# Software-pipelining the last attention pass: each node pair's normalisation and expert-gate tail is moved into the next pair's aggregation on Vector, Scalar and Tensor

A Trainium2 kernel in raw Bass, reviewed for correctness before it was run.

## The reference

~~~python
import numpy as np
import jax
import jax.numpy as jnp
def _softmax(x, axis=-1):
    return jax.nn.softmax(x, axis=axis)
def _gelu(x):
    return jax.nn.gelu(x, approximate=True)
def _silu(x):
    return jax.nn.silu(x)
def _sigmoid(x):
    return jax.nn.sigmoid(x)
def _layernorm(x, axis=-1, eps=1e-05):
    m = jnp.mean(x, axis=axis, keepdims=True)
    v = jnp.var(x, axis=axis, keepdims=True)
    return (x - m) / jnp.sqrt(v + eps)
def _scatter_add(tgt, idx, src, axis=0):
    return tgt.at[idx].add(src)
def _segment_sum(src, seg, n):
    return jax.ops.segment_sum(src, seg, n)
kernel_name = 'mk_gps_d1_gnn_r8_f77bd2'
def setup_inputs(seed: int=0):
    np.random.seed(seed)
    _w = jnp.asarray
    def _rec_inputs():
        import jax
        import jax.numpy as jnp
        _gk = jax.random.key(seed)
        x = -0.0003713 + 1 * jax.random.normal(jax.random.fold_in(_gk, 1), (6250, 256), jnp.float32)
        _s = jax.random.randint(jax.random.fold_in(_gk, 2), (50000,), 0, 6250, jnp.int32)
        _d = jax.random.randint(jax.random.fold_in(_gk, 3), (50000,), 0, 6250, jnp.int32)
        _loop = jnp.arange(6250, dtype=jnp.int32)
        src = jnp.concatenate([_s, _d, _loop])
        dst = jnp.concatenate([_d, _s, _loop])
        _o = jnp.argsort(dst, stable=True)
        src = src[_o]
        dst = dst[_o]
        return (x, src, dst)
    x, src, dst = _rec_inputs()
    def _L0_gnn_setup():
        import jax, jax.numpy as jnp
        import numpy as np
        N = 6250
        DEG = 16
        E = N * DEG
        F = 256
        H = 8
        DH = 32
        ALPHA = 0.2
        key = jax.random.key(seed)
        ks = jax.random.split(key, 6)
        h = jax.random.normal(ks[0], (N, F), jnp.float32)
        lim_w = 1.414 * np.sqrt(6.0 / (F + DH))
        W = jax.random.uniform(ks[1], (H, F, DH), jnp.float32, -lim_w, lim_w)
        bW = jnp.zeros((H, DH), jnp.float32)
        lim_a = 1.414 * np.sqrt(6.0 / (2 * DH + 1))
        a_src = jax.random.uniform(ks[2], (H, DH), jnp.float32, -lim_a, lim_a)
        a_dst = jax.random.uniform(ks[3], (H, DH), jnp.float32, -lim_a, lim_a)
        a_bias = jnp.zeros((H,), jnp.float32)
        src = jax.random.randint(ks[4], (E,), 0, N, dtype=jnp.int32)
        dst = jnp.repeat(jnp.arange(N, dtype=jnp.int32), DEG)
        return {'h': h, 'W': W, 'bW': bW, 'a_src': a_src, 'a_dst': a_dst, 'a_bias': a_bias, 'src': src, 'dst': dst}
    _L0_gnn_all = _L0_gnn_setup()
    _L0_gnn_in = {k: v for k, v in _L0_gnn_all.items() if k in ('W', 'bW', 'a_src', 'a_dst', 'a_bias')}
    del _L0_gnn_all
    def _L0_mix_setup():
        import jax, jax.numpy as jnp
        import numpy as np
        import math
        EMBED = 256
        HEADS = 4
        HEAD_DIM = EMBED // HEADS
        OUT_DIM = 256
        LN_EPS = 1e-05
        def _qkv_init(key):
            spread = math.sqrt(3.0 / EMBED)
            gain, delta = (0.01, 0.01)
            w = jax.random.uniform(key, (EMBED, EMBED), minval=-spread, maxval=spread) * gain
            return w + delta * jnp.eye(EMBED, dtype=w.dtype)
        def _layer_norm(x, g, b):
            mu = jnp.mean(x, axis=-1, keepdims=True)
            var = jnp.mean(jnp.square(x - mu), axis=-1, keepdims=True)
            return (x - mu) * jax.lax.rsqrt(var + LN_EPS) * g + b
        def _split_heads(x, B, S):
            return x.reshape(B, S, HEADS, HEAD_DIM).transpose(0, 2, 1, 3)
        key = jax.random.key(seed)
        ks = jax.random.split(key, 6)
        seq = jax.random.normal(ks[0], (4, 1024, EMBED), dtype=jnp.float32)
        wq = _qkv_init(ks[1])
        wk = _qkv_init(ks[2])
        wv = _qkv_init(ks[3])
        bound = 1.0 / math.sqrt(EMBED)
        wo = jax.random.uniform(ks[4], (OUT_DIM, EMBED), minval=-bound, maxval=bound)
        bo = jax.random.uniform(ks[5], (OUT_DIM,), minval=-bound, maxval=bound)
        ln_k_g = jnp.ones((HEAD_DIM,), jnp.float32)
        ln_k_b = jnp.zeros((HEAD_DIM,), jnp.float32)
        ln_v_g = jnp.ones((HEAD_DIM,), jnp.float32)
        ln_v_b = jnp.zeros((HEAD_DIM,), jnp.float32)
        return {'seq': seq, 'wq': wq, 'wk': wk, 'wv': wv, 'wo': wo, 'bo': bo, 'ln_k_g': ln_k_g, 'ln_k_b': ln_k_b, 'ln_v_g': ln_v_g, 'ln_v_b': ln_v_b}
    _L0_mix_all = _L0_mix_setup()
    _L0_mix_in = {k: v for k, v in _L0_mix_all.items() if k in ('wq', 'wk', 'wv', 'wo', 'bo', 'ln_k_g', 'ln_k_b', 'ln_v_g', 'ln_v_b')}
    del _L0_mix_all
    def _L0_ffn_setup():
        import jax, jax.numpy as jnp
        import numpy as np
        TOP_K = 2
        key = jax.random.key(seed)
        ks = jax.random.split(key, 4)
        B, L, D, H, E = (8, 512, 256, 1024, 8)
        s = 0.02
        return {'x': jax.random.normal(ks[0], (B, L, D), jnp.float32), 'Wg': jax.random.normal(ks[1], (D, E), jnp.float32) * s, 'bg': jnp.zeros((E,), jnp.float32), 'W1': jax.random.normal(ks[2], (E, D, H), jnp.float32) * s, 'b1': jnp.zeros((E, H), jnp.float32), 'W2': jax.random.normal(ks[3], (E, H, D), jnp.float32) * s, 'b2': jnp.zeros((E, D), jnp.float32)}
    _L0_ffn_all = _L0_ffn_setup()
    _L0_ffn_in = {k: v for k, v in _L0_ffn_all.items() if k in ('Wg', 'bg', 'W1', 'b1', 'W2', 'b2')}
    del _L0_ffn_all
    return {'x': x, 'src': src, 'dst': dst, 'L0_gnn_W': _L0_gnn_in['W'], 'L0_gnn_bW': _L0_gnn_in['bW'], 'L0_gnn_a_src': _L0_gnn_in['a_src'], 'L0_gnn_a_dst': _L0_gnn_in['a_dst'], 'L0_gnn_a_bias': _L0_gnn_in['a_bias'], 'L0_mix_wq': _L0_mix_in['wq'], 'L0_mix_wk': _L0_mix_in['wk'], 'L0_mix_wv': _L0_mix_in['wv'], 'L0_mix_wo': _L0_mix_in['wo'], 'L0_mix_bo': _L0_mix_in['bo'], 'L0_mix_ln_k_g': _L0_mix_in['ln_k_g'], 'L0_mix_ln_k_b': _L0_mix_in['ln_k_b'], 'L0_mix_ln_v_g': _L0_mix_in['ln_v_g'], 'L0_mix_ln_v_b': _L0_mix_in['ln_v_b'], 'L0_ffn_Wg': _L0_ffn_in['Wg'], 'L0_ffn_bg': _L0_ffn_in['bg'], 'L0_ffn_W1': _L0_ffn_in['W1'], 'L0_ffn_b1': _L0_ffn_in['b1'], 'L0_ffn_W2': _L0_ffn_in['W2'], 'L0_ffn_b2': _L0_ffn_in['b2']}
def reference(x, src, dst, L0_gnn_W, L0_gnn_bW, L0_gnn_a_src, L0_gnn_a_dst, L0_gnn_a_bias, L0_mix_wq, L0_mix_wk, L0_mix_wv, L0_mix_wo, L0_mix_bo, L0_mix_ln_k_g, L0_mix_ln_k_b, L0_mix_ln_v_g, L0_mix_ln_v_b, L0_ffn_Wg, L0_ffn_bg, L0_ffn_W1, L0_ffn_b1, L0_ffn_W2, L0_ffn_b2):
    import jax
    import jax.numpy as jnp
    def _L0_gnn_ref(h, W, bW, a_src, a_dst, a_bias, src, dst):
        import jax, jax.numpy as jnp
        import numpy as np
        N = 6250
        DEG = 16
        E = N * DEG
        F = 256
        H = 8
        DH = 32
        ALPHA = 0.2
        Wh = jnp.einsum('nf,hfd->nhd', h, W) + bW
        s1 = jnp.einsum('nhd,hd->nh', Wh, a_src)
        s2 = jnp.einsum('nhd,hd->nh', Wh, a_dst)
        e = jax.nn.leaky_relu(s1[src] + s2[dst] + a_bias, ALPHA)
        m = jax.ops.segment_max(e, dst, num_segments=N)
        ex = jnp.exp(e - m[dst])
        denom = jax.ops.segment_sum(ex, dst, num_segments=N)
        attn = ex / denom[dst]
        hp = jax.ops.segment_sum(attn[:, :, None] * Wh[src], dst, num_segments=N)
        return hp.reshape(N, H * DH)
    def _L0_mix_ref(seq, wq, wk, wv, wo, bo, ln_k_g, ln_k_b, ln_v_g, ln_v_b):
        import jax, jax.numpy as jnp
        import numpy as np
        import math
        EMBED = 256
        HEADS = 4
        HEAD_DIM = EMBED // HEADS
        OUT_DIM = 256
        LN_EPS = 1e-05
        def _qkv_init(key):
            spread = math.sqrt(3.0 / EMBED)
            gain, delta = (0.01, 0.01)
            w = jax.random.uniform(key, (EMBED, EMBED), minval=-spread, maxval=spread) * gain
            return w + delta * jnp.eye(EMBED, dtype=w.dtype)
        def _layer_norm(x, g, b):
            mu = jnp.mean(x, axis=-1, keepdims=True)
            var = jnp.mean(jnp.square(x - mu), axis=-1, keepdims=True)
            return (x - mu) * jax.lax.rsqrt(var + LN_EPS) * g + b
        def _split_heads(x, B, S):
            return x.reshape(B, S, HEADS, HEAD_DIM).transpose(0, 2, 1, 3)
        B, S, _ = seq.shape
        q = _split_heads(seq @ wq.T, B, S)
        k = _split_heads(seq @ wk.T, B, S)
        v = _split_heads(seq @ wv.T, B, S)
        k = _layer_norm(k, ln_k_g, ln_k_b)
        v = _layer_norm(v, ln_v_g, ln_v_b)
        kv = jnp.einsum('bhsd,bhse->bhde', k, v) / S
        ga = jnp.einsum('bhsd,bhde->bhse', q, kv)
        ga = ga.transpose(0, 2, 1, 3).reshape(B, S, EMBED)
        return ga @ wo.T + bo
    def _L0_ffn_ref(x, Wg, bg, W1, b1, W2, b2):
        import jax, jax.numpy as jnp
        import numpy as np
        TOP_K = 2
        B, L, D = x.shape
        E = W1.shape[0]
        xf = x.reshape(-1, D)
        gate_logits = xf @ Wg + bg
        top_w, top_i = jax.lax.top_k(gate_logits, TOP_K)
        top_w = jax.nn.softmax(top_w, axis=-1)
        w_dense = jnp.sum(jax.nn.one_hot(top_i, E, dtype=xf.dtype) * top_w[..., None], axis=1)
        out = jnp.zeros_like(xf)
        for e in range(E):
            h = jax.nn.gelu(xf @ W1[e] + b1[e], approximate=False)
            out = out + w_dense[:, e:e + 1] * (h @ W2[e] + b2[e])
        return out.reshape(B, L, D)
    xn = _layernorm(x, axis=-1)
    x = x + _L0_gnn_ref(xn, L0_gnn_W, L0_gnn_bW, L0_gnn_a_src, L0_gnn_a_dst, L0_gnn_a_bias, src, dst) + _L0_mix_ref(xn[None], L0_mix_wq, L0_mix_wk, L0_mix_wv, L0_mix_wo, L0_mix_bo, L0_mix_ln_k_g, L0_mix_ln_k_b, L0_mix_ln_v_g, L0_mix_ln_v_b)[0]
    x = x + _L0_ffn_ref(_layernorm(x, axis=-1)[None], L0_ffn_Wg, L0_ffn_bg, L0_ffn_W1, L0_ffn_b1, L0_ffn_W2, L0_ffn_b2)[0]
    return x
_drawn_inputs = setup_inputs
def setup_inputs(seed=0):
    import zlib
    import numpy as np
    out = dict(_drawn_inputs(seed))
    spreads = {'L0_gnn_bW': (0.0, 0.1),
     'L0_gnn_a_bias': (0.0, 0.747),
     'L0_mix_ln_k_g': (1.0, 0.6),
     'L0_mix_ln_k_b': (0.0, 0.8),
     'L0_mix_ln_v_g': (1.0, 0.6),
     'L0_mix_ln_v_b': (0.0, 0.8),
     'L0_ffn_bg': (0.0, 0.312),
     'L0_ffn_b1': (0.0, 0.48),
     'L0_ffn_b2': (0.0, 0.358)}
    factors = {'L0_mix_wq': 8.0, 'L0_mix_wk': 8.0, 'L0_mix_wv': 8.0, 'L0_mix_wo': 8.0, 'L0_mix_bo': 4.518}
    for name, (base, spread) in spreads.items():
        noise = np.random.default_rng([zlib.crc32(name.encode()), seed]).standard_normal(out[name].shape)
        drawn = base * np.exp(spread * noise) if base else spread * noise
        out[name] = jnp.asarray(drawn.astype(out[name].dtype))
    for name, factor in factors.items():
        out[name] = (out[name] * factor).astype(out[name].dtype)
    return out
~~~

## The kernel before

This version passed the check below.

Parts that the change does not touch are left out, as marked.

~~~python
from contextlib import ExitStack
import concourse.bass as bass
from concourse import mybir
F32 = mybir.dt.float32
BF16 = mybir.dt.bfloat16
I32 = mybir.dt.int32
ALU = mybir.AluOpType
ACT = mybir.ActivationFunctionType
AX = mybir.AxisListType
MAXOP = bass.bass_isa.ReduceOp.max
P = 128
N = 6250
D = 256
KD = D // P
NT = 50
NP = NT * P
NPAIR = NT // 2
H, DH = 8, 32
ROW = D + H
WCOL = D + 2 * H
MH, MD = 4, 64
E_REAL = 2 * 50000 + N
EC = 832
EP = EC * P
HC = 32
NHIST = EC // (2 * HC)
WIN = 24
SG = 2
NG = WIN // SG
WSTEP, WLEN = 16, 40
NWROW = (EP - WLEN) // WSTEP + 1
WT = 10
NBUCK = 64
BT = 512 // NBUCK
NE, HID = 8, 1024
XROW = D + NE + 1
NOWHERE = 1 << 20
SPLIT = 9
FC = HID // P
TT = 256
XT = 58
TAIL = N - (N // P) * P
TAIL_T = N // P
EPS = 1e-5
ALPHA = 0.2
LOW, LOWER = -1e29, -1e30
assert NPAIR * 2 == NT and E_REAL <= EP and EC == NHIST * 2 * HC and TAIL_T == NT - 2
class Chain:
# ... lines 49 to 53 left out
    def wait(self, upto=None):
        self.eng.wait_ge(self.sem, self.base + (self.n if upto is None else upto))
    def link(self, ins):
        self.step(ins)
        self.wait()
    def at(self, base):
        self.base, self.n = base, 0
def gps_layer(nc, x, src, dst, dst_next, gW, gbW, gas, gad, gab, wkvT, wq, woT, bo, lng, lnb,
              Wg, bg, W1, b1, W2, b2, out):
    ctx = ExitStack()
    def sb(name, shape, dt=F32):
        return ctx.enter_context(nc.sbuf_tensor(name, shape, dt))
    def sem(name):
        return ctx.enter_context(nc.semaphore(name))
    def dram(name, shape, dt=F32):
        return nc.dram_tensor(name, shape, dt, kind="Internal").ap()
    with ctx:
# ... lines 71 to 187 left out
        msk, pos, m01_ = carve(shared, dict(start=0, sizes=[2 * NT * NE, NT * NE, NT * NE // 2]))
        logit = sb("logit", [P, NT, NE])[:, :, :]
        baseg = sb("baseg", [P, 2, D])[:, :, :]
        xn2s = sb("xn2s", [P, 2, D])[:, :, :]
# ... lines 192 to 205 left out
        b1s = b1s.rearrange("p (s c) -> p s c", s=2)
        b2s = b2s.rearrange("p (s n) -> p s n", s=2)
        xs_s = xs_s.rearrange("p (a d) -> p a d", a=2)
        xTe = xTe.rearrange("p (b k n) -> p b k n", b=2, k=KD)
        hT = hT.rearrange("p (c n) -> p c n", c=FC)
        ysb = shared[:, 0:2 * D].rearrange("p (a d) -> p a d", a=2)
        bank = [ctx.enter_context(nc.psum_tensor(f"bank{i}", [P, 512], F32)) for i in range(8)]
        S = {}
        for name in """consts pool_step pool_khat dve_step dve_end passed act_step weights_in edges_in
            order_seen order_red order_known sort_in next_in sort_step sort_free sort_key sort_ps cur_in sort_placed sort_sent sorted
            hist_oh hist_used deg_ready rowp_ps ohd_ready cnt_ps cnt_used rank_ready ord_stored ord_in win_done
            mx_ready mx_done whs_free bases_free var_ready rstd_ready xn_ready tp_ready xT_ready wh_ps wh_ready
            s2_ready s2_sent s2_free s2_in kv_ps sq_ready kvar_ready krs_ready kn_ready khat_ready kv_done kvd_ready t1_ps t1_ready
            mix_ps mix_ready mw_in mxs_ready base_ps base_ready tables_ready lwin_ready lwin_in idx_step
            x_ready x_win_in x_idx_ready x_pass x_done l_ready basei_ready g_blank slots_filled
            y_step lg_done v2_ready r2_ready xn2_ready xn2_copied tp2_ready xTr_ready lg_ps x1_sent
            m01_ready pre_ps gap_ready gexp_ready slot_ready bounds_ready xs_blank xs_done xs_in xte_ps xte_ready
            h_ps h_ready y_ps y_ready ys_done ys_free""".split():
            S[name] = sem(name)
        for pass_ in ("x", "l"):
            for name in "f_in ex_in f_ready ex_ready accf_ready acc_ps unit".split():
                S[pass_, name] = sem(f"{pass_}_{name}")
            for name in "idxs_ready gath_in prod".split():
                S[pass_, name] = [sem(f"{pass_}_{name}_a"), sem(f"{pass_}_{name}_b")]
        for name in """wh_stored base_stored baseg_in ew_in ew_used""".split():
            S[name] = [sem(name + "_a"), sem(name + "_b")]
        def apart(eng):
            eng.sem_inc(S["passed"], 1)
        block = ctx.enter_context(nc.Block())
        NLOAD = 15
        unit_bound = NPAIR * (EP // WIN)
        @block.sync
        def _(sp):
            sp.dma_start(bcol, dst.rearrange("(p j) -> p j", j=EC)).then_inc(S["edges_in"], 16)
            sp.dma_start(dnext, dst_next.rearrange("(p j) -> p j", j=EC)).then_inc(S["edges_in"], 16)
            w = lambda o, i: sp.dma_start(o, i).then_inc(S["weights_in"], 16)
            w(wcat[:, :, 0:D], gW.rearrange("(k p) c -> p k c", p=P))
            w(avec[:, 0, :], gas.partition_broadcast(P))
# ... lines 244 to 250 left out
            w(wg_s[:, :, :], Wg.rearrange("(k p) c -> p k c", p=P))
            w(bg_b[:, :], bg.partition_broadcast(P))
            for i in range(4):
                lo, hi = NT * i // 4, NT * (i + 1) // 4
# ... lines 255 to 259 left out
            for i in range(XT // 2):
                sp.dma_start(xs_tab[i * 2 * TT:(i + 1) * 2 * TT, :].rearrange("(a p) c -> p a c", p=P),
                             blank[:, :].unsqueeze(1).to_broadcast([P, 2 * TT // P, XROW])).then_inc(S["xs_blank"], 16)
            sp.wait_ge(S["order_known"], 1)
            unsorted = sp.value_load(falls[0:1, 0:1], min_val=0, max_val=1)
            with sp.If(unsorted > 0):
                sp.dma_start(srcc, src.rearrange("(p j) -> p j", j=EC)).then_inc(S["sort_in"], 16)
                sp.dma_start(dstc, dst.rearrange("(p j) -> p j", j=EC)).then_inc(S["sort_in"], 16)
# ... lines 268 to 300 left out
        def _(pool):
            def gather(o, table, index):
                return pool.indirect_dma_start(out=o, out_offset=None, in_=table,
                                               in_offset=bass.IndirectOffsetOnAxis(ap=index, axis=0))
            def scatter(table, index, i, **more):
                return pool.indirect_dma_start(out=table, out_offset=bass.IndirectOffsetOnAxis(ap=index, axis=0),
                                               in_=i, in_offset=None, **more)
# ... lines 308 to 412 left out
            with pool.Fori(0, NPAIR) as i:
# ... lines 414 to 418 left out
                for b in range(2):
                    gather(baseg[:, b, :], base_tab, basei[:, b:b + 1]).then_inc(S["baseg_in"][b], 16)
            def x1_out(lo, hi):
                for t in range(lo, hi):
                    scatter(out, ordn[:, t, 0:1], x_all[:, t, :], bounds_check=N - 1, oob_is_err=False).then_inc(S["x1_sent"], 16)
            pool.wait_ge(S["lg_done"], 1)
            x1_out(0, NT // 3)
            pool.wait_ge(S["slot_ready"], 1)
            pool.wait_ge(S["xs_blank"], 16 * (XT // 2))
            for t in range(NT):
                for j in range(2):
                    scatter(xs_tab, sloti[:, j, t:t + 1], xrow_all[:, t, :],
                            bounds_check=XT * TT - 1, oob_is_err=False).then_inc(S["xs_done"], 16)
            pool.wait_ge(S["xs_done"], 16 * 2 * NT)
            ntile = pool.value_load(ebnd[0:1, 1, NE - 1:NE], min_val=1, max_val=XT - 1)
            pool.sem_inc(S["ys_free"], 1)
            pool.sem_inc(S["slots_filled"], 1)
            x1_out(NT // 3, NT)
            pool.wait_ge(S["x1_sent"], 16 * NT)
            with pool.Fori(0, ntile) as i:
                pool.wait_ge(S["y_ready"], i + 2)
                apart(pool)
                for a in range(2):
                    scatter(out, metao[:, a, NE:NE + 1].bitcast(I32), ysb[:, a, :], bounds_check=N - 1, oob_is_err=False,
                            compute_op=ALU.add).then_inc(S["ys_done"], 16)
                pool.wait_ge(S["ys_done"], i * 32 + 32)
                pool.sem_inc(S["ys_free"], 1)
        @block.scalar
        def _(act):
# ... lines 448 to 450 left out
            root(rs[:, :, 1], rs[:, :, 0], S["rstd_ready"])
            def evacuate(i, first=False):
                act.wait_ge(S["tp_ready"], i + 1)
                if not first:
                    act.wait_ge(S["kv_ps"], i * 2)
                pair = bank[5][:, :].rearrange("p (k n) -> p k n", k=KD)
                nc.scalar.copy(xTs, pair).then_inc(S["xT_ready"], 1)
                nc.scalar.copy(xT_all[:, :, bass.ds(i * (2 * P), 2 * P)], pair).then_inc(S["xT_ready"], 1)
            def spreads(i, more=True):
                for b in range(2):
                    act.wait_ge(S["kv_ps"], i * 2 + (b + 1))
# ... lines 462 to 466 left out
                root(kvr[:, 1, :, :], kvr[:, 0, :, :], S["krs_ready"])
            evacuate(0, True)
            spreads(0)
            with act.Fori(1, NPAIR - 1) as i:
                evacuate(i)
                spreads(i)
            evacuate(NPAIR - 1)
            spreads(NPAIR - 1, False)
            with act.Fori(0, NPAIR) as i:
                act.wait_ge(S["base_ps"], i + 1)
                nc.scalar.copy(mxs, xT_all[:, :, bass.ds(i * (2 * P), 2 * P)]).then_inc(S["mxs_ready"], 1)
            def exponentials(p, u, b):
                act.wait_ge(S[p, "f_in"], u * 2 + (b + 1))
                nc.scalar.activation(es[:, 3, :], es[:, 2, :], ACT.Exp).then_inc(S[p, "f_ready"], 1)
                act.wait_ge(S[p, "ex_in"], u * 2 + (b + 1))
                nc.scalar.activation(ez[:, :, :], ez[:, :, :], ACT.Exp).then_inc(S[p, "ex_ready"], 1)
            act.wait_ge(S["tables_ready"], 1)
            nx = act.value_load(nextra[0:1, 0:1], min_val=0, max_val=EP // WIN)
            with act.If(nx > 0):
                with act.Fori(0, nx) as w:
                    act.wait_ge(S["x_ready"], w + 1)
                    apart(act)
                    lo = act.value_load(ctl[0:1, 0:1], min_val=0, max_val=unit_bound)
                    npr = act.value_load(ctl[0:1, 3:4], min_val=1, max_val=NPAIR)
                    with act.Fori(0, npr) as i:
                        for b in range(2):
                            exponentials("x", i + lo, b)
                    act.wait_ge(S["x_done"], w + 1)
                    apart(act)
            act.wait_ge(S["l_ready"], 1)
            with act.Fori(0, NPAIR) as i:
                for b in range(2):
                    exponentials("l", i, b)
                act.wait_ge(S["v2_ready"], i + 1)
                root(rs[:, :, 1], rs[:, :, 0], S["r2_ready"])
                act.wait_ge(S["xn2_ready"], i + 1)
                nc.scalar.copy(xrow_all[:, bass.ds(i * 2, 2), 0:D], xn2s).then_inc(S["xn2_copied"], 1)
                act.wait_ge(S["tp2_ready"], i + 1)
                nc.scalar.copy(xTr, bank[5][:, :].rearrange("p (k n) -> p k n", k=KD)).then_inc(S["xTr_ready"], 1)
            act.wait_ge(S["gap_ready"], 1)
            nc.scalar.activation(small[:, 3, :], small[:, 2, :], ACT.Exp).then_inc(S["gexp_ready"], 1)
            def weights(e, s):
                ew = lambda o, i: act.dma_start(o, i).then_inc(S["ew_in"][s], 16)
                ew(w1s[:, s, :, :], W1[bass.ds(e * D, D), :].rearrange("(k p) f -> p k f", p=P))
                ew(w2s[:, s, :, :], W2[bass.ds(e * HID, HID), :].rearrange("(c p) n -> p c n", p=P))
                ew(b1s[:, s, :], b1[bass.ds(e * P, P), :])
                ew(b2s[:, s, :], b2[bass.ds(e, 1), :].to_broadcast([P, D]))
            act.sem_inc(S["h_ready"], 4)
            act.wait_ge(S["slot_ready"], 1)
            weights(0, 0)
            weights(1, 1)
            def expert(ep, s):
                lo = act.value_load(ebnd[0:1, 0, bass.ds(ep * 2 + s, 1)], min_val=0, max_val=XT - 2)
                hi = act.value_load(ebnd[0:1, 1, bass.ds(ep * 2 + s, 1)], min_val=1, max_val=XT - 1)
                act.wait_ge(S["ew_in"][s], ep * 64 + 64)
# ... lines 522 to 534 left out
        def _(v):
# ... lines 536 to 547 left out
            with v.Fori(0, NHIST) as i:
                for a in range(2):
                    v.wait_ge(S["hist_used"], i * 2 + (a + 1))
                    cols = bass.ds(i * (2 * HC) + a * HC, HC)
                    tt(oh_b[:, a], bcol[:, cols].unsqueeze(2).to_broadcast([P, HC, P]),
                       iota_i[:, :].unsqueeze(1).to_broadcast([P, HC, P]), ALU.is_equal)
                    tt(oh_a[:, a], acol[:, cols].unsqueeze(2).to_broadcast([P, HC, NT]),
                       iota_i[:, 0:NT].unsqueeze(1).to_broadcast([P, HC, NT]), ALU.is_equal).then_inc(S["hist_oh"], 1)
            v.wait_ge(S["hist_used"], 2 * NHIST + 3)
            ch.link(copy(deg[:, :], bank[0][:, 0:NT]))
# ... lines 558 to 641 left out
            def x_rows(i):
                return lambda b: x_all[:, bass.ds(i * 2 + b, 1), :].rearrange("p o d -> p (o d)")
            def first_phase(i, now=True, ahead=True):
                if ahead:
                    for b in range(2):
# ... lines 647 to 691 left out
                if now:
                    v.wait_ge(S["krs_ready"], i + 1)
                    v.wait_ge(S["kv_done"], i + 1)
                    for b in range(2):
                        tt(kvs[:, b, :].rearrange("p (h d) -> p h d", d=MD), bank[2 + b][:, :].rearrange("p (h d) -> p h d", d=MD),
                           kvr[:, 1, b, :].unsqueeze(2).to_broadcast([P, 8, MD]), ALU.mult).then_inc(S["kn_ready"], 1)
            first_phase(-1, now=False)
            start, per = ch.base + ch.n, 11
# ... lines 700 to 754 left out
            with v.Fori(SPLIT, NPAIR - 1) as i:
                ch.at(i * per + (start - SPLIT * per))
                first_phase(i)
            ch.at(start + (NPAIR - 1 - SPLIT) * per)
            first_phase(NPAIR - 1, ahead=False)
            v.wait_ge(S["lwin_in"], 16 * NT)
            for gr in range(NT // WT):
                shifted(ch, gr, idx)
            v.wait_ge(S["s2_in"], 16)
            ch.wait()
# ... lines 765 to 779 left out
            v.sem_inc(S["mix_ready"], 1)
            start, per = ch.base + ch.n, 5
            with v.Fori(0, NPAIR) as i:
                ch.at(i * per + start)
                v.wait_ge(S["base_ps"], i + 2)
                v.wait_ge(S["bases_free"], i + 1)
                for b in range(2):
                    ch.step(tt(base_s[:, b, :], bank[b][:, 0:D], bo_b[:, :], ALU.add))
                ch.wait()
                for b in range(2):
                    ch.step(tt(base_s[:, b, :], base_s[:, b, :], x_rows(i)(b), ALU.add))
                ch.wait()
                v.sem_inc(S["base_ready"], 1)
                ch.step(copy(x_all[:, bass.ds(i * 2, 2), :], zeros[:, :].unsqueeze(1).to_broadcast([P, 2, D])))
                assert ch.n == per, ch.n
            ch.at(start + NPAIR * per)
            UNIT = 14
            def stage(p, i, b, index):
                copy(idxs[:, b, :], index[:, bass.ds(i * 2 + b, 1), :].rearrange("p o k -> p (o k)")
                     ).then_inc(S[p, "idxs_ready"][b], 1)
            def attend(p, cu, i, u, b):
                cu.at(u * (2 * UNIT) + b * UNIT)
                t = i * 2 + b
                one = lambda a: a[:, bass.ds(t, 1), :].rearrange("p o h -> p (o h)")
                ngath = v.value_load(gcum[0:1, b, bass.ds(i, 1)], min_val=1, max_val=NT * EP)
                v.wait_ge(S[p, "gath_in"][b], ngath * (16 * SG))
                cu.step(ts(pen[:, :], iota_f[:, 0:WIN], deg[:, bass.ds(t, 1)], LOWER, ALU.is_ge, ALU.mult))
                cu.link(tt(ez[:, :, :], gath[:, b, :, D:ROW], s2_all[:, bass.ds(t, 1), :].to_broadcast([P, WIN, H]), ALU.add))
                cu.link(nc.vector.scalar_tensor_tensor(ez[:, :, :], ez[:, :, :], ALPHA, ez[:, :, :], ALU.mult, ALU.max))
                cu.link(tt(ez[:, :, :], ez[:, :, :], pen[:, :].unsqueeze(2).to_broadcast([P, WIN, H]), ALU.add))
                cu.link(reduce(es[:, 0, :], ez[:, :, :].rearrange("p k h -> p h k"), AX.X, ALU.max))
                cu.link(tt(es[:, 1, :], es[:, 0, :], one(m_all), ALU.max))
                cu.link(tt(es[:, 2, :], one(m_all), es[:, 1, :], ALU.subtract))
                v.sem_inc(S[p, "f_in"], 1)
                cu.step(copy(one(m_all), es[:, 1, :]))
                cu.link(tt(ez[:, :, :], ez[:, :, :], es[:, 1, :].unsqueeze(1).to_broadcast([P, WIN, H]), ALU.subtract))
                v.sem_inc(S[p, "ex_in"], 1)
                v.wait_ge(S[p, "f_ready"], u * 2 + (b + 1))
                cu.step(tt(accf[:, :].rearrange("p (h d) -> p h d", h=H), one(x_all).rearrange("p (h d) -> p h d", h=H),
                           es[:, 3, :].unsqueeze(2).to_broadcast([P, H, DH]), ALU.mult))
                cu.step(tt(es[:, 4, :], one(den_all), es[:, 3, :], ALU.mult))
                cu.wait()
                v.sem_inc(S[p, "accf_ready"], 1)
                v.wait_ge(S[p, "ex_ready"], u * 2 + (b + 1))
                ng = v.value_load(groups[0:1, bass.ds(t, 1)], min_val=1, max_val=NG)
                for q in range(NG):
                    ks = slice(q * SG, (q + 1) * SG)
                    rows = gath[:, b, ks, 0:D].rearrange("p k (h d) -> p k h d", h=H)
                    with v.If(ng > q):
                        tt(rows, rows, ez[:, ks, :].unsqueeze(3).to_broadcast([P, SG, H, DH]), ALU.mult).then_inc(S[p, "prod"][b], 1)
                cu.link(reduce(es[:, 5, :], ez[:, :, :].rearrange("p k h -> p h k"), AX.X, ALU.add))
                cu.step(tt(one(den_all), es[:, 4, :], es[:, 5, :], ALU.add))
                v.wait_ge(S[p, "acc_ps"], u * 2 + (b + 1))
                apart(v)
                cu.step(copy(one(x_all), bank[b][:, 0:D]))
                cu.wait()
                apart(v)
                assert cu.n == UNIT, cu.n
            def next_stage(p, i, b, n, index):
                with v.If(i < n - 1):
                    stage(p, i + 1, b, index)
            cx, ci, cu = Chain(v, S["x_pass"]), Chain(v, S["idx_step"]), Chain(v, S["x", "unit"])
            PASS, IDX = 33, 8
            nx = v.value_load(nextra[0:1, 0:1], min_val=0, max_val=EP // WIN)
            for a, f in ((deg, -float(WIN)), (rowp, float(WIN)), (mxrem, -float(WIN))):
                ch.link(ts(ctlf[:, 2:3], nextra[:, 0:1], f, None, ALU.mult))
                ch.link(ts(a[:, :], a[:, :], ctlf[:, 2:3], None, ALU.add))
            with v.If(nx > 0):
                with v.Fori(0, nx) as w:
                    cx.at(w * PASS)
                    slot_groups(cx)
                    cx.link(ts(small[:, 1, :], mxrem[:, :], 0.0, None, ALU.is_gt))
                    cx.link(inner_sum(ctlf[:, 1:2], small[:, 1, :]))
                    cx.step(ts(ctl[:, 3:4], ctlf[:, 1:2], 1.0, None, ALU.add))
                    cx.link(ts(ctlf[:, 2:3], ctlf[:, 1:2], (WT - 1) / 2, 1.0 / WT, ALU.add, ALU.mult))
                    cx.step(ts(ctl[:, 3:4], ctl[:, 3:4], 1, None, ALU.arith_shift_right))
                    cx.step(copy(ctl[:, 2:3], ctlf[:, 2:3]))
# ... lines 857 to 871 left out
                    v.wait_ge(S["x_win_in"], nwt * (16 * WT))
                    ci.at(w * (IDX * NT // WT))
                    for gr in range(NT // WT):
                        with v.If(ngr > gr):
                            n0 = ci.n
                            shifted(ci, gr, idx_x)
                            assert ci.n - n0 == IDX, ci.n - n0
                        with v.Else():
                            v.sem_inc(S["idx_step"], IDX)
                    v.sem_inc(S["x_idx_ready"], 1)
                    for b in range(2):
                        stage("x", 0, b, idx_x)
                    with v.Fori(0, npr) as i:
                        for b in range(2):
                            attend("x", cu, i, i + lo, b)
                            next_stage("x", i, b, npr, idx_x)
                    v.wait_ge(S["x", "unit"], (lo + npr) * (2 * UNIT))
                    apart(v)
                    cx.step(ts(deg[:, :], deg[:, :], float(WIN), None, ALU.add))
                    cx.step(ts(rowp[:, :], rowp[:, :], -float(WIN), None, ALU.add))
                    cx.step(ts(mxrem[:, :], mxrem[:, :], float(WIN), None, ALU.add))
                    cx.wait()
                    apart(v)
                    assert cx.n == PASS, cx.n
                    v.sem_inc(S["x_done"], 1)
            slot_groups(ch)
            ch.link(nc.vector.memset(ctlf[:, :], 0.0))
            group_sums(ch, groups[:, :])
            ch.wait()
            v.sem_inc(S["l_ready"], 1)
            for b in range(2):
                stage("l", 0, b, idx)
            cl, ce = Chain(v, S["l", "unit"]), Chain(v, S["dve_end"])
            per = 14
            with v.Fori(0, NPAIR) as i:
                copy(basei[:, :], ordn[:, bass.ds(i * 2, 2), 0]).then_inc(S["basei_ready"], 1)
                for b in range(2):
                    attend("l", cl, i, i, b)
                    next_stage("l", i, b, NPAIR, idx)
                ce.at(i * per)
                heads = lambda a: a.rearrange("p (h d) -> p h d", h=H)
                one = lambda a, b: a[:, bass.ds(i * 2 + b, 1), :].rearrange("p o h -> p (o h)")
                pair = den_all[:, bass.ds(i * 2, 2), :]
                ce.link(ts(pair, pair, 1e-30, None, ALU.max))
                apart(v)
                ce.link(nc.vector.reciprocal(pair, pair))
                for b in range(2):
                    ce.step(tt(heads(x_rows(i)(b)), heads(x_rows(i)(b)), one(den_all, b).unsqueeze(2).to_broadcast([P, H, DH]), ALU.mult))
                ce.wait()
                for b in range(2):
                    v.wait_ge(S["baseg_in"][b], i * 16 + 16)
                    ce.step(tt(x_rows(i)(b), x_rows(i)(b), baseg[:, b, :], ALU.add))
                ce.wait()
                apart(v)
                for b in range(2):
                    ce.step(nc.vector.bn_stats(stats[:, b, :], x_rows(i)(b)))
                ce.wait()
                apart(v)
                for b in range(2):
                    ce.step(nc.vector.bn_aggr(mv[:, b, :], stats[:, b, :]))
                ce.wait()
                ce.link(ts(vare[:, :], mv[:, :, 1], EPS, None, ALU.add))
                nc.vector.reciprocal(rs[:, :, 0], vare[:, :]).then_inc(S["v2_ready"], 1)
                v.wait_ge(S["r2_ready"], i + 1)
                for b in range(2):
                    ce.step(ts(xn2s[:, b, :], x_rows(i)(b), mv[:, b, 0:1], rs[:, b, 1:2], ALU.subtract, ALU.mult))
                ce.wait()
                v.sem_inc(S["xn2_ready"], 1)
                v.wait_ge(S["lg_ps"], i + 1)
                ce.link(tt(logit[:, bass.ds(i * 2, 2), :], bank[6][:, 0:2 * NE].rearrange("p (b e) -> p b e", b=2),
                           bg_b[:, :].unsqueeze(1).to_broadcast([P, 2, NE]), ALU.add))
                assert ce.n == per, ce.n
            ce.at(NPAIR * per)
            v.sem_inc(S["lg_done"], 1)
            bt = lambda a: a.unsqueeze(2).to_broadcast([P, NT, NE, NE])
            be = lambda a: a.unsqueeze(3).to_broadcast([P, NT, NE, NE])
            ce.step(tt(cmp8, bt(logit), be(logit), ALU.is_gt))
            ce.step(tt(cmp8b, bt(logit), be(logit), ALU.is_equal))
            ce.step(tt(tri8, iota_f[:, 0:NE].unsqueeze(1).to_broadcast([P, NE, NE]),
                       iota_f[:, 0:NE].unsqueeze(2).to_broadcast([P, NE, NE]), ALU.is_lt))
            ce.wait()
            ce.link(tt(cmp8b, cmp8b, tri8.unsqueeze(1).to_broadcast([P, NT, NE, NE]), ALU.mult))
            ce.link(tt(cmp8, cmp8, cmp8b, ALU.add))
            ce.link(inner_sum(pos, cmp8))
            for j in range(2):
                ce.step(ts(msk[:, j], pos, float(j), None, ALU.is_equal))
            ce.wait()
            for j in range(2):
                ce.step(tt(cmp8[:, :, j, :], msk[:, j], logit, ALU.mult))
            ce.wait()
            for j in range(2):
# ... lines 963 to 966 left out
            for j in range(2):
                ce.step(tt(msk[:, j], msk[:, j], valid[:, :].unsqueeze(2).to_broadcast([P, NT, NE]), ALU.mult))
            ce.wait()
            ce.link(tt(m01.rearrange("p (t e) -> p t e", t=NT), msk[:, 0], msk[:, 1], ALU.add))
# ... lines 971 to 991 left out
            ce.link(tt(pos, pos, tex3.rearrange("p e t -> p t e"), ALU.add))
            ce.link(tt(pos, pos, cnt[:, 0, :].unsqueeze(1).to_broadcast([P, NT, NE]), ALU.add))
            for j in range(2):
                ce.step(tt(cmp8[:, :, j, :], msk[:, j], pos, ALU.mult))
# ... lines 996 to 1007 left out
            for j in range(2):
                ce.step(tt(msk[:, j], msk[:, j], wts[:, j, :].unsqueeze(2).to_broadcast([P, NT, NE]), ALU.mult))
            ce.wait()
            v.wait_ge(S["xn2_copied"], NPAIR)
            ce.step(tt(xrow_all[:, :, D:D + NE], msk[:, 0], msk[:, 1], ALU.add))
            ce.link(copy(xrow_all[:, :, D + NE:XROW].bitcast(I32), ordn[:, :, 0:1]))
# ... lines 1014 to 1046 left out
        def _(pe):
# ... lines 1048 to 1052 left out
            with pe.Fori(0, NHIST) as i:
                for a in range(2):
# ... lines 1055 to 1057 left out
                    last.then_inc(S["hist_used"], 1)
            mm(bank[0][:, 0:NT], onesb[:, :], zb, start=False, stop=True).then_inc(S["hist_used"], 1)
            pe.wait_ge(S["deg_ready"], 1)
            mm(bank[1][:, 0:NT], ltf[:, :], deg[:, :], start=True, stop=True)
            mm(bank[1][:, 64:64 + NT], onesf[:, :], deg[:, :], start=True, stop=True).then_inc(S["rowp_ps"], 1)
            pe.wait_ge(S["order_known"], 1)
            unsorted = pe.value_load(falls[0:1, 0:1], min_val=0, max_val=1)
            with pe.If(unsorted > 0):
                with pe.Fori(0, EC) as j:
                    pe.wait_ge(S["sort_key"], j + 1)
                    mm(bank[2][:, 0:P], key_b, ident[:, :], start=True, stop=True).then_inc(S["sort_ps"], 1)
            pe.wait_ge(S["ohd_ready"], 1)
            for n, lo in enumerate(range(0, NT, BT)):
# ... lines 1071 to 1075 left out
                mm(bank[bk][:, 0:k * NBUCK], ltb[:, :], oh, start=True, stop=True)
                mm(bank[bk + 1][:, 0:k * NBUCK], onesb[:, :], oh, start=True, stop=True).then_inc(S["cnt_ps"], 1)
            pe.wait_ge(S["cnt_used"], (NT + BT - 1) // BT)
            mm(bank[4][:, 0:D], ident[:, :], zeros[:, :], start=True, stop=False)
            pe.sem_inc(S["kv_done"], 1)
            def kv_outer(i, rows=(P, P)):
# ... lines 1082 to 1087 left out
                last.then_inc(S["kv_done"], 1)
            def first_phase(i, first=False):
                pe.wait_ge(S["xn_ready"], i + 1)
                if not first:
# ... lines 1092 to 1103 left out
                last.then_inc(S["wh_ps"], 1)
                if not first:
                    pe.wait_ge(S["kn_ready"], i * 2)
                for b in range(2):
                    for k in range(KD):
                        last = mm(bank[2 + b][:, :], xTs[:, k, b * P:(b + 1) * P], wkv[:, k, :], start=(k == 0), stop=(k == KD - 1))
                    last.then_inc(S["kv_ps"], 1)
            first_phase(0, True)
            with pe.Fori(1, NPAIR) as i:
                first_phase(i)
                kv_outer(i - 1)
            kv_outer(NPAIR - 1, (TAIL, 0))
            mm(bank[4][:, 0:D], ident[:, :], zeros[:, :], start=False, stop=True).then_inc(S["kv_done"], 1)
            pe.wait_ge(S["mw_in"], 32)
            pe.wait_ge(S["kvd_ready"], 1)
            for j in range(2):
                last = mm(bank[6][:, j * D:(j + 1) * D], kvd[:, j, :], wq_s[:, j, :], start=True, stop=True)
            last.then_inc(S["t1_ps"], 1)
            pe.wait_ge(S["t1_ready"], 1)
# ... lines 1123 to 1127 left out
            pe.sem_inc(S["base_ps"], 1)
            def mixed(i, first=False):
                pe.wait_ge(S["mxs_ready"], i + 1)
                if not first:
                    pe.wait_ge(S["base_ready"], i)
                for b in range(2):
                    for k in range(KD):
                        last = mm(bank[b][:, 0:D], mxs[:, k, b * P:(b + 1) * P], mixw[:, k, :], start=(k == 0), stop=(k == KD - 1))
                last.then_inc(S["base_ps"], 1)
            mixed(0, True)
            with pe.Fori(1, NPAIR) as i:
                mixed(i)
            def slot_sums(p, i, u, b):
                ng = pe.value_load(groups[0:1, bass.ds(i * 2 + b, 1)], min_val=1, max_val=NG)
                nprod = pe.value_load(gbase[0:1, b, bass.ds(i, 1)], min_val=0, max_val=NT * EP)
                pe.wait_ge(S[p, "accf_ready"], u * 2 + (b + 1))
                mm(bank[b][:, 0:D], ident[:, :], accf[:, :], start=True, stop=False)
                for q in range(NG):
                    with pe.If(ng > q):
                        pe.wait_ge(S[p, "prod"][b], nprod + (q + 1))
                        for k in range(q * SG, (q + 1) * SG):
                            mm(bank[b][:, 0:D], ident[:, :], gath[:, b, k, 0:D], start=False, stop=False)
                mm(bank[b][:, 0:D], ident[:, :], zeros[:, :], start=False, stop=True).then_inc(S[p, "acc_ps"], 1)
            pe.wait_ge(S["tables_ready"], 1)
            nx = pe.value_load(nextra[0:1, 0:1], min_val=0, max_val=EP // WIN)
            with pe.If(nx > 0):
                with pe.Fori(0, nx) as w:
                    pe.wait_ge(S["x_ready"], w + 1)
                    apart(pe)
                    lo = pe.value_load(ctl[0:1, 0:1], min_val=0, max_val=unit_bound)
                    npr = pe.value_load(ctl[0:1, 3:4], min_val=1, max_val=NPAIR)
                    with pe.Fori(0, npr) as i:
                        for b in range(2):
                            slot_sums("x", i, i + lo, b)
                    pe.wait_ge(S["x_done"], w + 1)
                    apart(pe)
            pe.wait_ge(S["l_ready"], 1)
            with pe.Fori(0, NPAIR) as i:
                for b in range(2):
                    slot_sums("l", i, i, b)
                pe.wait_ge(S["xn2_ready"], i + 1)
                for k in range(KD):
                    for b in range(2):
                        last = nc.tensor.transpose(bank[5][:, k * 2 * P + b * P:k * 2 * P + (b + 1) * P],
                                                   xn2s[:, b, k * P:(k + 1) * P], ident[:, :])
                last.then_inc(S["tp2_ready"], 1)
                pe.wait_ge(S["xTr_ready"], i + 1)
                for b in range(2):
                    for k in range(KD):
                        last = mm(bank[6][:, b * NE:(b + 1) * NE], xTr[:, k, b * P:(b + 1) * P], wg_s[:, k, :], start=(k == 0), stop=(k == KD - 1))
                last.then_inc(S["lg_ps"], 1)
            pe.wait_ge(S["m01_ready"], 1)
            mm(bank[0][:, 0:NT * NE], ltb[:, :], m01, start=True, stop=True)
            mm(bank[1][:, 0:NT * NE], onesb[:, :], m01, start=True, stop=True).then_inc(S["pre_ps"], 1)
            def tokens_in(i, first=False):
                pe.wait_ge(S["xs_in"], i * 16 + 16)
                if not first:
                    pe.wait_ge(S["xte_ready"], i)
                for k in range(KD):
                    for a in range(2):
                        last = nc.tensor.transpose(bank[6][:, k * TT + a * P:k * TT + (a + 1) * P],
                                                   xs_s[:, a, k * P:(k + 1) * P], ident[:, :])
                last.then_inc(S["xte_ps"], 1)
            pe.wait_ge(S["bounds_ready"], 1)
            tokens_in(0, True)
            with pe.Fori(0, NE // 2) as ep:
                for s in range(2):
# ... lines 1195 to 1222 left out
def kernel(x, src, dst, L0_gnn_W, L0_gnn_bW, L0_gnn_a_src, L0_gnn_a_dst, L0_gnn_a_bias, L0_mix_wq, L0_mix_wk, L0_mix_wv,
# ... lines 1224 to 1227 left out
    from concourse.bass_utils import run_bass_kernel_spmd as run
    a = lambda v: np.ascontiguousarray(np.asarray(v))
    src_, dst_ = a(src), a(dst)
    arrays = {
# ... lines 1232 to 1254 left out
    args = [nc.dram_tensor(f"in_{n}", v.shape, mybir.dt.from_np(v.dtype), kind="ExternalInput").ap() for n, v in arrays.items()]
    out = nc.dram_tensor("out", (N, D), F32, kind="ExternalOutput").ap()
# ... lines 1257 to 1260 left out
~~~

## The change

The change takes the tail of a node pair (divide by the softmax sum, add the base rows, layer norm, transpose, gate logits) off the critical path. Vector runs the tail of pair i-1 inside `attend` of pair i, where it would otherwise wait for the Tensor engine's slot sums, while Scalar and Tensor run their shares one pair late. Scalar now evacuates the gate logits from PSUM under a new semaphore `lg_copied`. The gate bias is added once for all tiles after the loop.

~~~diff
--- before.py
+++ after.py
@@ -217,9 +217,9 @@
             mx_ready mx_done whs_free bases_free var_ready rstd_ready xn_ready tp_ready xT_ready wh_ps wh_ready
             s2_ready s2_sent s2_free s2_in kv_ps sq_ready kvar_ready krs_ready kn_ready khat_ready kv_done kvd_ready t1_ps t1_ready
             mix_ps mix_ready mw_in mxs_ready base_ps base_ready tables_ready lwin_ready lwin_in idx_step
             x_ready x_win_in x_idx_ready x_pass x_done l_ready basei_ready g_blank slots_filled
-            y_step lg_done v2_ready r2_ready xn2_ready xn2_copied tp2_ready xTr_ready lg_ps x1_sent
+            y_step lg_done lg_copied v2_ready r2_ready xn2_ready xn2_copied tp2_ready xTr_ready lg_ps x1_sent
             m01_ready pre_ps gap_ready gexp_ready slot_ready bounds_ready xs_blank xs_done xs_in xte_ps xte_ready
             h_ps h_ready y_ps y_ready ys_done ys_free""".split():
             S[name] = sem(name)
         for pass_ in ("x", "l"):
@@ -493,17 +493,30 @@
                             exponentials("x", i + lo, b)
                     act.wait_ge(S["x_done"], w + 1)
                     apart(act)
             act.wait_ge(S["l_ready"], 1)
-            with act.Fori(0, NPAIR) as i:
-                for b in range(2):
-                    exponentials("l", i, b)
+            act.sem_inc(S["lg_copied"], 1)
+            def x1_root(i):
                 act.wait_ge(S["v2_ready"], i + 1)
                 root(rs[:, :, 1], rs[:, :, 0], S["r2_ready"])
+            def x1_out(i):
                 act.wait_ge(S["xn2_ready"], i + 1)
                 nc.scalar.copy(xrow_all[:, bass.ds(i * 2, 2), 0:D], xn2s).then_inc(S["xn2_copied"], 1)
                 act.wait_ge(S["tp2_ready"], i + 1)
                 nc.scalar.copy(xTr, bank[5][:, :].rearrange("p (k n) -> p k n", k=KD)).then_inc(S["xTr_ready"], 1)
+                act.wait_ge(S["xn2_copied"], i + 1)
+                act.wait_ge(S["lg_ps"], i + 1)
+                nc.scalar.copy(logit[:, bass.ds(i * 2, 2), :], bank[6][:, 0:2 * NE].rearrange("p (b e) -> p b e", b=2)
+                               ).then_inc(S["lg_copied"], 1)
+            for b in range(2):
+                exponentials("l", 0, b)
+            with act.Fori(1, NPAIR) as i:
+                exponentials("l", i, 0)
+                x1_root(i - 1)
+                exponentials("l", i, 1)
+                x1_out(i - 1)
+            x1_root(NPAIR - 1)
+            x1_out(NPAIR - 1)
             act.wait_ge(S["gap_ready"], 1)
             nc.scalar.activation(small[:, 3, :], small[:, 2, :], ACT.Exp).then_inc(S["gexp_ready"], 1)
             def weights(e, s):
                 ew = lambda o, i: act.dma_start(o, i).then_inc(S["ew_in"][s], 16)
@@ -796,9 +809,9 @@
             UNIT = 14
             def stage(p, i, b, index):
                 copy(idxs[:, b, :], index[:, bass.ds(i * 2 + b, 1), :].rearrange("p o k -> p (o k)")
                      ).then_inc(S[p, "idxs_ready"][b], 1)
-            def attend(p, cu, i, u, b):
+            def attend(p, cu, i, u, b, meanwhile=None):
                 cu.at(u * (2 * UNIT) + b * UNIT)
                 t = i * 2 + b
                 one = lambda a: a[:, bass.ds(t, 1), :].rearrange("p o h -> p (o h)")
                 ngath = v.value_load(gcum[0:1, b, bass.ds(i, 1)], min_val=1, max_val=NT * EP)
@@ -828,17 +841,22 @@
                     with v.If(ng > q):
                         tt(rows, rows, ez[:, ks, :].unsqueeze(3).to_broadcast([P, SG, H, DH]), ALU.mult).then_inc(S[p, "prod"][b], 1)
                 cu.link(reduce(es[:, 5, :], ez[:, :, :].rearrange("p k h -> p h k"), AX.X, ALU.add))
                 cu.step(tt(one(den_all), es[:, 4, :], es[:, 5, :], ALU.add))
+                if meanwhile:
+                    meanwhile()
                 v.wait_ge(S[p, "acc_ps"], u * 2 + (b + 1))
                 apart(v)
                 cu.step(copy(one(x_all), bank[b][:, 0:D]))
                 cu.wait()
                 apart(v)
                 assert cu.n == UNIT, cu.n
             def next_stage(p, i, b, n, index):
-                with v.If(i < n - 1):
+                if isinstance(i, int):
                     stage(p, i + 1, b, index)
+                else:
+                    with v.If(i < n - 1):
+                        stage(p, i + 1, b, index)
             cx, ci, cu = Chain(v, S["x_pass"]), Chain(v, S["idx_step"]), Chain(v, S["x", "unit"])
             PASS, IDX = 33, 8
             nx = v.value_load(nextra[0:1, 0:1], min_val=0, max_val=EP // WIN)
             for a, f in ((deg, -float(WIN)), (rowp, float(WIN)), (mxrem, -float(WIN))):
@@ -901,16 +919,14 @@
             v.sem_inc(S["l_ready"], 1)
             for b in range(2):
                 stage("l", 0, b, idx)
             cl, ce = Chain(v, S["l", "unit"]), Chain(v, S["dve_end"])
-            per = 14
-            with v.Fori(0, NPAIR) as i:
+            per = 13
+            heads = lambda a: a.rearrange("p (h d) -> p h d", h=H)
+            def nodes(i):
                 copy(basei[:, :], ordn[:, bass.ds(i * 2, 2), 0]).then_inc(S["basei_ready"], 1)
-                for b in range(2):
-                    attend("l", cl, i, i, b)
-                    next_stage("l", i, b, NPAIR, idx)
+            def x1_rows(i):
                 ce.at(i * per)
-                heads = lambda a: a.rearrange("p (h d) -> p h d", h=H)
                 one = lambda a, b: a[:, bass.ds(i * 2 + b, 1), :].rearrange("p o h -> p (o h)")
                 pair = den_all[:, bass.ds(i * 2, 2), :]
                 ce.link(ts(pair, pair, 1e-30, None, ALU.max))
                 apart(v)
@@ -931,19 +947,35 @@
                     ce.step(nc.vector.bn_aggr(mv[:, b, :], stats[:, b, :]))
                 ce.wait()
                 ce.link(ts(vare[:, :], mv[:, :, 1], EPS, None, ALU.add))
                 nc.vector.reciprocal(rs[:, :, 0], vare[:, :]).then_inc(S["v2_ready"], 1)
+            def x1_norm(i):
+                ce.at(i * per + (per - 2))
                 v.wait_ge(S["r2_ready"], i + 1)
+                v.wait_ge(S["lg_copied"], i + 1)
                 for b in range(2):
                     ce.step(ts(xn2s[:, b, :], x_rows(i)(b), mv[:, b, 0:1], rs[:, b, 1:2], ALU.subtract, ALU.mult))
                 ce.wait()
                 v.sem_inc(S["xn2_ready"], 1)
-                v.wait_ge(S["lg_ps"], i + 1)
-                ce.link(tt(logit[:, bass.ds(i * 2, 2), :], bank[6][:, 0:2 * NE].rearrange("p (b e) -> p b e", b=2),
-                           bg_b[:, :].unsqueeze(1).to_broadcast([P, 2, NE]), ALU.add))
-                assert ce.n == per, ce.n
+                assert ce.n == 2, ce.n
+            def l_pair(i, first=False):
+                def between_a():
+                    x1_rows(i - 1)
+                    nodes(i)
+                attend("l", cl, i, i, 0, None if first else between_a)
+                next_stage("l", i, 0, NPAIR, idx)
+                attend("l", cl, i, i, 1, None if first else lambda: x1_norm(i - 1))
+                next_stage("l", i, 1, NPAIR, idx)
+            nodes(0)
+            l_pair(0, True)
+            with v.Fori(1, NPAIR) as i:
+                l_pair(i)
+            x1_rows(NPAIR - 1)
+            x1_norm(NPAIR - 1)
             ce.at(NPAIR * per)
             v.sem_inc(S["lg_done"], 1)
+            v.wait_ge(S["lg_copied"], NPAIR + 1)
+            ce.link(tt(logit, logit, bg_b[:, :].unsqueeze(1).to_broadcast([P, NT, NE]), ALU.add))
             bt = lambda a: a.unsqueeze(2).to_broadcast([P, NT, NE, NE])
             be = lambda a: a.unsqueeze(3).to_broadcast([P, NT, NE, NE])
             ce.step(tt(cmp8, bt(logit), be(logit), ALU.is_gt))
             ce.step(tt(cmp8b, bt(logit), be(logit), ALU.is_equal))
@@ -1161,11 +1193,9 @@
                             slot_sums("x", i, i + lo, b)
                     pe.wait_ge(S["x_done"], w + 1)
                     apart(pe)
             pe.wait_ge(S["l_ready"], 1)
-            with pe.Fori(0, NPAIR) as i:
-                for b in range(2):
-                    slot_sums("l", i, i, b)
+            def gate(i):
                 pe.wait_ge(S["xn2_ready"], i + 1)
                 for k in range(KD):
                     for b in range(2):
                         last = nc.tensor.transpose(bank[5][:, k * 2 * P + b * P:k * 2 * P + (b + 1) * P],
@@ -1175,8 +1205,15 @@
                 for b in range(2):
                     for k in range(KD):
                         last = mm(bank[6][:, b * NE:(b + 1) * NE], xTr[:, k, b * P:(b + 1) * P], wg_s[:, k, :], start=(k == 0), stop=(k == KD - 1))
                 last.then_inc(S["lg_ps"], 1)
+            for b in range(2):
+                slot_sums("l", 0, 0, b)
+            with pe.Fori(1, NPAIR) as i:
+                for b in range(2):
+                    slot_sums("l", i, i, b)
+                gate(i - 1)
+            gate(NPAIR - 1)
             pe.wait_ge(S["m01_ready"], 1)
             mm(bank[0][:, 0:NT * NE], ltb[:, :], m01, start=True, stop=True)
             mm(bank[1][:, 0:NT * NE], onesb[:, :], m01, start=True, stop=True).then_inc(S["pre_ps"], 1)
             def tokens_in(i, first=False):
~~~

## The check

The check is the build for the chip, then a run in the instruction-level simulator with its race detector on. The run must end, and the outputs must be finite and agree with the reference within bounds. The ways it can end:

A. it passes
B. a data race: two accesses to the same memory (SBUF, PSUM or DRAM) that nothing orders, a PSUM bank conflict among them
C. a semaphore race: a wait that different increments can meet, or an increment or clear that is not ordered with a wait and can change what the wait sees
D. deadlock or hang: instructions wait on each other for ever, whether the build finds the cycle, the simulator stops, or the run times out
E. NaN or inf turns up in an output or on the way
F. wrong values: finite, but they differ from the reference by more than the check allows
G. a read of memory that was never written or still holds another tile's data, or an access out of bounds
H. the build refuses the kernel: no space, an operand or instruction that the hardware rules do not allow, or a check of the builder such as low-precision accumulation
I. the chip stops the program with an error

## The review, before the run

The risk is ordering: one pair's tail now overlaps the next pair's attention, so every single-buffered tail tile needs a fresh argument.

**Engine order, trip i.**
- Vector runs `attend(i,0)` up to the `den_all` step, then `x1_rows(i-1)`, `nodes(i)` and the `acc_ps` wait. It then runs `attend(i,1)` up to the same step, `x1_norm(i-1)` and the `acc_ps` wait.
- Scalar runs `exponentials(i,0)`, `x1_root(i-1)`, `exponentials(i,1)`, `x1_out(i-1)`.
- Tensor runs both `slot_sums`, then `gate(i-1)`.
- `x1_norm(i-1)` needs `r2_ready` >= i, raised before Scalar reaches `exponentials(i,1)`. It needs `lg_copied` >= i, raised in `x1_out(i-2)`. `slot_sums(i,1)` does not depend on `gate(i-1)`. No cycle appears among these three engines.

**`lg_copied`.** `act.sem_inc(S["lg_copied"], 1)` primes it, so after `x1_out(j)` it holds j+2. `x1_norm(j)` waits for j+1, meaning copy j-1 is done; j=0 passes on the prime. The end wait is NPAIR+1 = 26 = 1+25. Copy j cannot precede `x1_norm(j)`, so no wait can be met by a different increment.

**`xn2s`.** Vector writes it; Tensor transposes and Scalar copies it. Scalar waits for `xn2_copied` and `lg_ps` before the logit copy. `lg_copied` therefore covers both readers before the next overwrite.

**`bank[5]`, `bank[6]`, `xTr`.** The next `gate` waits for `xn2_ready`, which follows `lg_copied`, so Scalar's read of `bank[6]` is over. `bank[5]` is closed by `xTr_ready`. `xTr` is rewritten only after Scalar has waited for `lg_ps`. Vector no longer reads `bank[6]`. Banks 0 and 1 keep their `accf_ready`/`acc_ps` order.

**`baseg`, `basei`.** `x1_rows(i-1)` waits for both `baseg_in` at 16*i, reads, then `ce.wait()`. Only then does `nodes(i)` rewrite `basei` and raise `basei_ready`. The gather for pair i cannot overtake the reads, nor can `basei` change under a gather.

**`rs`, `mv`, `stats`, `x_all`, `den_all`.** Tail rows belong to pair i-1 and attention rows to pair i, so the slices are disjoint. The previous pair's rows were closed by `cu.wait()`. `rs` and `mv` are reused only after `x1_norm`'s `ce.wait()`.

**Chain counts.** `x1_rows` makes 1+1+2+2+2+2+1 = 11 steps and `x1_norm` 2, so 13 = `per`. The second half starts at `i * per + (per - 2)`, which is offset 11. After the loop `ce.at(NPAIR * per)` is 325 = 25*13. `cu` still has 14 steps, since `meanwhile` uses only `ce`.

**Peeled trips.** With i=0, `next_stage` takes the `isinstance(i, int)` branch and stages pair 1. The loop covers 1..24 and the tail 24. `(i - 1) * 2 + b` stays within 0..47 inside the loop. `basei_ready` is raised 25 times.

**Logits.** Scalar's fp32 copy followed by one broadcast add gives the same sum as before. The add is linked before `cmp8` is formed. `bg_b` broadcasts to [P, NT, NE].

**`lg_done`.** It is now raised before the last `gate` completes. Its visible waiter, Pool, scatters `x_all`, which is final after `x1_rows(24)`. `m01_ready` still follows the final `lg_copied` wait, so later uses of banks 0, 1 and 6 are ordered.

**Least trust.** Pool's body before the `baseg` gathers is not shown. If it waited for `basei_ready` ahead of the slot gathers, `attend(1,0)` would deadlock, because `nodes(1)` now follows its `gath_in` wait. The `baseg` gathers close the loop body, and the `stage` prefetch makes sense only if the slot gathers come first, so this is unlikely. Two smaller doubts are an unseen alias between `xTr` and attention scratch, and an unseen waiter on `lg_done`. Four extra `value_load` calls on Vector and four on Tensor cost registers. One more semaphore makes about 141, of the 256 on the core, of which some are reserved.

Chances: A 80%, B 6%, C 2%, D 5%, E 1%, F 2%, G 1%, H 3%, I 0%.

Forecast: A

## The result

The version passed the check.

## Which parts matter

Each of these was run through the same check:

- the change without its part at lines 497 to 506 (from `with act.Fori(0, NPAIR) as i:`) of the kernel before: deadlocked ("DeadlockException: Deadlock detected! / simulate(): machine quiescent with 10 timeline(s) still parked — deadlock: /   core 0 I-1487: parked on SemWait { wait: SyncWait { sync_type: semaphore, id: 174, ant_name: Some("basei_ready"), wait_mode: sem_ge_reg, wait_value: None, wait_reg: Some("Pool_tmp_1214") }, receive_overhead_ns: 8 }")
- the change without its part at lines 935 to 946 (from `v.wait_ge(S["r2_ready"], i + 1)`) of the kernel before: failed with a data race ("RaceCondition: Single-core race (core 0) / WRITE(gath) without proper synchronization with prior op WRITE(gath) which is DVE instruction #839, but this WRITE is only synchronized with DVE instructions through #837. The current op is SDMA packets on SWDGE queue 0 (qPoolDynamic) engines 0,1,2,3,4,5,6,7,8,9,10,11,12,13,14,15 (#174 on engine 0). / Prior Instruction I-3950 : DVE TensorTensor out=[dt.float32@gath_set:[[12672, 128], [1, 3200]]] in=[dt.float32@logit_set:[[400, 128], [8, 50], [0, 8], [1, 8]], dt.float32@logit_set:[[400, 128], [1, 400], [0, 8]]] o")

## Why

The version holds because Scalar, Tensor and Vector were all shifted by one pair together, and each single-buffered tile kept a semaphore between its last reader and its next writer.

**Scalar order.** In `attend`, Vector passes `v.wait_ge(S[p, "f_ready"], u * 2 + (b + 1))` before it reaches `meanwhile()`. For pair 1, b=0, that wait is for 3. Only afterwards come `x1_rows(0)`, which raises `v2_ready`, and `nodes(1)`, which raises `basei_ready`.

The new Scalar code puts `exponentials("l", i, 0)` ahead of `x1_root(i - 1)`, so the 3 arrives. The first left-out run restores the old loop, where the tail's `act.wait_ge(S["v2_ready"], i + 1)` stands before the next trip's exponentials. Scalar then waits for a `v2_ready` that Vector raises only after the `f_ready` it is waiting for.

That run deadlocked, with Pool parked on `basei_ready`. This fits, since `nodes(1)` lies behind Vector's wait. The old loop also has no `lg_copied` increment, which would have stopped `x1_norm(0)` later. The `f_ready` wait comes first in code order.

A smaller slip has the same shape: `x1_out(i - 1)` before `exponentials("l", i, 1)` would wait for an `xn2_ready` that Vector raises after that `f_ready` (not run).

**`lg_copied`.** The prime adds 1 and each `x1_out(j)` adds 1. `x1_norm(j)` waits for j+1, which means copy j-1 is done. Before that copy Scalar waits for `xn2_copied` and `lg_ps`, so both readers of `xn2s` are finished. The final wait, `NPAIR + 1` = 26, equals 1+25. Without the prime, `x1_norm(0)` would wait for a copy that itself needs `xn2_ready` from `x1_norm(0)` (not run on its own).

**Tensor order.** `gate(i - 1)` follows both `slot_sums` of pair i. An unshifted `gate(i)` would wait for `xn2_ready`, now raised in `attend(i+1, 1)`. Vector gets there only past `acc_ps` of `attend(i+1, 0)`, which Tensor would not yet have supplied (not run).

**Chain counts.** `x1_rows` makes 11 steps and `x1_norm` 2, so `per = 13`, and `x1_norm` restarts at `i * per + (per - 2)`. Keeping 14 would make the `ce.wait()` in `x1_norm(0)` ask for 14 when 13 steps had been made, so it would not be met (not run).

**`baseg` and `basei`.** `x1_rows(i - 1)` waits for `baseg_in`, reads the rows and closes with `ce.wait()`. `nodes(i)` then allows the next gather. The pass also shows that pair 1's first slot gathers do not need `nodes(1)`, since that call follows the `gath_in` wait.

**`gath` reuse.** The second left-out run removes more than the normalisation split. The calls to `nodes`, `l_pair`, `x1_rows` and `x1_norm` stand in the same part, so Vector goes straight from the two `stage` calls to the expert ranking.

The race report names a Vector op that reads `logit` in the `bt`/`be` shapes and writes into `gath_set`. The ranking scratch therefore lies in the gather buffer, and a gather was still to land there. In the full version, `attend(24, b)` waits for `gath_in` and then `acc_ps` before the ranking starts, so gathers and Tensor's reads are over.

**Not settled.** The second run does not test the split at `x1_norm`, only that the pass must run. No run removes the Tensor shift, and the prime and the `xn2_copied` wait were removed only together with the whole new Scalar loop, in the first run. Nothing shown says whether the version is faster.

## On a chip

The pass leaves open whether the overlap saves time on a chip. By the SBUF page of the Trainium skill, a Vector op in a two-port mode keeps GpSimd from writing DMA descriptors, and this version changes which Vector work runs beside gathers on the software queue. No chip run is shown.

## The review in hindsight

The forecast was right. The deciding step was the engine order written out for one trip, above all that Scalar's `exponentials(i,0)` comes before `x1_root(i-1)`. The first left-out run, which restored the old order and also dropped the `lg_copied` increments, deadlocked, which agrees with this. The `lg_copied` count, 26 against 1+25, closed the new wait after the loop.

The place it trusted least, Pool's wait on `basei_ready` relative to the slot gathers, was a fair choice. The passing run closes it, and the deadlocked run shows Pool parked on exactly that semaphore once Vector stalls earlier.

One real gap remains. The review listed banks and tail tiles, but did not argue why `gath` is free when the ranking begins. Its only alias doubt named `xTr`. The overlay of the ranking scratch on the gather buffer is in lines left out above, so it could not be read there. A line on when the last reader of `gath` finishes, namely the `acc_ps` wait in `attend(24, 1)`, would have covered it.

## What to carry to other kernels

When a loop's tail is moved into the next trip on one engine, write out the waits of every engine for trip 1 and check that each partner that waits for what the tail raises, ahead of work that the next trip needs, was shifted too. Here, leaving Scalar's old loop in place deadlocked. For each single-buffered tile in the tail, name its last reader and the increment that lets the next write begin, and count priming increments against the last wait. When the loop feeds later code, also check which scratch that code lays over the loop's buffers; the second run raced on such an overlay when the Vector loop was missing.
